# A change to a kernel

A Trainium2 kernel in raw Bass. Each change is traced through the code before it is run; then its result is given, and at the end why.

## The inputs

From the reference program:

~~~python
kernel_name = 'mk_gps_d1_gnn_r8_3eda02'
~~~

The reference program's inputs, by name, type and shape:

~~~text
x: float32 [6250, 256]
src: int32 [200000]
dst: int32 [200000]
L0_gnn_W: float32 [256, 256]
L0_gnn_att_src: float32 [8, 32]
L0_gnn_att_dst: float32 [8, 32]
L0_gnn_bias: float32 [256]
L0_mix_Wqkv: float32 [768, 256]
L0_mix_bqkv: float32 [768]
L0_mix_Wproj: float32 [256, 256]
L0_mix_bproj: float32 [256]
L0_mix_temperature: float32 [1, 8, 1, 1]
L0_ffn_gate_w: float32 [256, 16]
L0_ffn_gate_b: float32 [16]
L0_ffn_w1: float32 [16, 256, 512]
L0_ffn_b1: float32 [16, 512]
L0_ffn_w2: float32 [16, 512, 256]
L0_ffn_b2: float32 [16, 256]
L0_ffn_gamma: float32 [256]
L0_ffn_beta: float32 [256]
~~~

## The kernel

This version passes the check below. Parts that the changes do not touch are left out, as marked.

~~~python
from contextlib import ExitStack
import concourse.bass as bass
from concourse import mybir
F32 = mybir.dt.float32
BF16 = mybir.dt.bfloat16
I32 = mybir.dt.int32
U32 = mybir.dt.uint32
ALU = mybir.AluOpType
ACT = mybir.ActivationFunctionType
AXX = mybir.AxisListType.X
RMAX = bass.bass_isa.ReduceOp.max
P = 128
N = 6250
E = 200000
D = 256
H = 8
C = D // H
T = 50
NFULL = N // P
NREST = N - NFULL * P
BLOCKS = -(-N // P)
TILES_PER_CHUNK = 4
CHUNK = TILES_PER_CHUNK * P
CHUNKS = 392
STEPS = CHUNKS + BLOCKS - 1
ROW = D + H
V1 = C + 1
DIAGS = C // 2 + 1
HALF = H // 2
FEAT = (DIAGS - 1) * C
FCH = FEAT // P
WRAP = C + DIAGS - 1
NEXP, FF = 16, 512
SLOT_ROWS = 2 * P
# ... lines 35 to 45 left out
SLOPE = 0.2
PAD_DST = 1 << 20
# ... lines 48 to 50 left out
GW = GT4 * P
GROUPS_Q = -(-T // GT4)
# ... lines 53 to 55 left out
TQ = (GROUPS_Q + 1) * GT4
SCR = 3
FR = 8
# ... lines 59 to 62 left out
def wait(eng, sem, value):
    if isinstance(value, int) and value <= 0:
        return
    eng.wait_ge(sem, value)
# ... lines 67 to 97 left out
def gps_layer(nc, x, src, dst, gnn_W, att_src, att_dst, gnn_bias, Wqkv, bqkv, Wproj, bproj, temperature,
              gate_w, gate_b, w1, b1, w2, b2, gamma, beta, out):
    top = ExitStack()
    def sb(name, shape, dt=F32, ctx=None):
        return (ctx or top).enter_context(nc.sbuf_tensor(name, shape, dt))
    def ps(name, shape, ctx):
        return ctx.enter_context(nc.psum_tensor(name, shape, F32))
    def sem(name, ctx=None):
        return (ctx or top).enter_context(nc.semaphore(name))
    with top:
# ... lines 108 to 110 left out
        dst_pad = nc.dram_tensor("dst_pad", (CHUNKS, CHUNK), I32).ap()
        dst_bc = nc.dram_tensor("dst_bc", (4 * P, CHUNK), BF16).ap()
# ... lines 113 to 116 left out
        ident = sb("ident", [P, P])
        iota_row = sb("iota_row", [P, NEXP])
        iota_col = sb("iota_col", [P, 1])
        iota_neg = sb("iota_neg", [P, 1])
        ones = sb("ones", [P, P])
        valid = sb("valid", [P, T])
        iota_bf = sb("iota_bf", [P, P], BF16)
        adm_parts = sb("adm_parts", [P, T, 3, 2 * H], BF16)
        b_gnn = sb("b_gnn", [P, D])
        acc = sb("acc", [P, T, ROW])
# ... lines 127 to 136 left out
        sel_sum = sb("sel_sum", [P, FEAT], ctx=early)
# ... lines 138 to 140 left out
        HT = FEAT // 2
        GK = HT + 1
        G4 = 4
        SP_ = G4 * P
        dst_t = sb("dst_t", [P, SP_, TILES_PER_CHUNK], BF16, ctx=early)
        tables = sb("tables", [2 * C + 1, SP_], I32, ctx=early)
# ... lines 147 to 152 stand in the diff
        b_qkv = sb("b_qkv", [P, 3 * D], ctx=setup)
        ss_scale = sb("ss_scale", [P, 2 * H], ctx=setup)
        nrm_scale = sb("nrm_scale", [P, 2 * H], ctx=setup)
# ... lines 156 to 158 left out
        a_s = sb("a_s", [P, T, H], ctx=setup)
        meet = sb("meet", [P, FCH + 1, C], ctx=setup)
        tg_sb = [sb(f"tg_sb{i}", [P, GK + P + 1], ctx=setup) for i in range(2)]
        with ExitStack() as c:
# ... lines 163 to 169 left out
            pad_i = sb("pad_i", [P, CHUNK], I32, ctx=c)
            pad_s = sb("pad_s", [P, CHUNK], I32, ctx=c)
            iota_i = sb("iota_i", [P, P], I32, ctx=c)
            iota_ci = sb("iota_ci", [P, 1], I32, ctx=c)
            b1_raw = sb("b1_raw", [NEXP * FF // P, P], ctx=c)
# ... lines 175 to 180 stand in the diff
            x_zeroed = sem("x_zeroed", c)
            x_in = [sem(f"x_in{i}", c) for i in range(4)]
# ... lines 183 to 187 left out
            pads_set = sem("pads_set", c)
            scratch_out = sem("scratch_out", c)
# ... lines 190 to 200 left out
            block = c.enter_context(nc.Block())
            turns = []
            for kc in range(2):
# ... lines 204 to 206 left out
                for m in range(2):
                    turns.append((raw_p[:, m, kc * P:(kc + 1) * P], wp_t[:, kc, m * P:(m + 1) * P]))
# ... lines 209 to 214 stand in the diff
                    sp.dma_start(resid[:, q * n:(q + 1) * n, :],
                                 x[q * n * P:(q + 1) * n * P, :].rearrange("(t p) f -> p t f", p=P)).then_inc(x_in[q], 16)
                sp.dma_start(resid[0:NREST, NFULL, :], x[NFULL * P:N, :]).then_inc(x_rest_in, 16)
# ... lines 218 to 223 left out
                for h in range(H):
                    p0 = (h % 4) * C
# ... lines 226 to 238 stand in the diff
                lo = LIST_TILES * LIST_CHUNKS
                sp.dma_start(src_lists[:, lo:full, :], src[lo * CHUNK:full * CHUNK].rearrange("(a p u) -> p a u", p=P, u=u4)).then_inc(scratch_out, 16)
                sp.wait_ge(lists_padded, 16)
                sp.dma_start(src_lists[0:last, full:full + 1, :].rearrange("p a u -> p (a u)"),
                             src[full * CHUNK:E].rearrange("(p u) -> p u", u=u4)).then_inc(scratch_out, 16)
                sp.dma_start(slot_x[SPARE * SLOT_ROWS:(SPARE + 1) * SLOT_ROWS, :].rearrange("(t p) f -> p t f", p=P),
# ... lines 245 to 251 stand in the diff
            @block.gpsimd
            def _(pool):
                pool.memset(ident[:], 0.0)
                pool.memset(ones[:], 1.0)
                pool.memset(valid[:], 1.0)
                pool.iota(iota_i[:], [[1, P]], base=0, channel_multiplier=0)
                pool.iota(iota_ci[:], [[1, 1]], base=0, channel_multiplier=1).then_inc(iotas, 1)
                pool.drain()
                pool.affine_select(out=ident[:], in_=ident[:], compare_op=ALU.not_equal, fill=1.0, base=0,
                                   pattern=[[-1, P]], channel_multiplier=1).then_inc(ident_ready, 1)
                pool.affine_select(out=valid[:], in_=valid[:], compare_op=ALU.is_ge, fill=0.0, base=N - 1,
                                   pattern=[[-P, T]], channel_multiplier=-1)
# ... lines 264 to 269 stand in the diff
                dve.memset(att_bd[:], 0.0).then_inc(att_zeroed, 1)
                dve.memset(pad_s[:], 0).then_inc(pads_set, 1)
                dve.memset(pad_i[:], PAD_DST).then_inc(pads_set, 1)
                dve.memset(zrow[:], 0.0).then_inc(pads_set, 1)
# ... lines 274 to 279 left out
                dve.tensor_copy(iota_col[:], iota_ci[:])
                dve.tensor_scalar(iota_neg[:], iota_ci[:], -1.0, None, ALU.mult)
                dve.wait_ge(ident_ready, 1)
                for half in range(2):
                    dve.tensor_reduce(once[:, half * C:(half + 1) * C], ident[:].rearrange("p (j i) -> p i j", i=C), AXX, ALU.add)
# ... lines 285 to 289 left out
                base = once[:, 0:1]
                dve.tensor_tensor(sel_sum[:].rearrange("p (d i) -> p d i", i=C), once[:, 0:C].unsqueeze(1).broadcast_to([P, DIAGS - 1, C]),
                                  bass.AP(base.tensor, base.offset, [[base.ap[0][0], P], [1, DIAGS - 1], [1, C]]), ALU.add).then_inc(sel_built, 1)
                id4 = ident[:].rearrange("p (j a b) -> p j a b", j=HALF, a=2)
                far4 = sel_far[:].rearrange("p (j a b) -> p j a b", j=HALF, a=2)
# ... lines 295 to 306 stand in the diff
                dve.wait_ge(std_ready, 1)
                dve.reciprocal(rstd[:], rstd[:])
# ... lines 309 to 316 left out
            @block.tensor
            def _(pe):
                pe.wait_ge(ident_ready, 1)
                pe.wait_ge(sel_built, 1)
# ... lines 321 to 326 stand in the diff
                        pe.wait_ge(copied, n - 1)
                    pe.transpose(pt[n % 2][:, 0:P], a, ident[:]).then_inc(turned, 1)
                n = len(turns)
                pe.wait_ge(copied, n - 1)
                pe.transpose(pt[n % 2][:, 0:NEXP * FF // P], b1_raw[:], ident[0:NEXP * FF // P, 0:NEXP * FF // P]).then_inc(turned, 1)
                pe.wait_ge(copied, n)
                pe.wait_ge(att_in, 2 * H * 16)
                for m in range(2):
                    for kc in range(2):
                        mm = pe.matmul(pw[:, m * 2 * H:(m + 1) * 2 * H], gw_t[:, kc, m * P:(m + 1) * P], att_bd[:, kc, :],
                                       start=(kc == 0), stop=(kc == 1))
                mm.then_inc(watt_ready, 1)
            @block.scalar
            def _(act):
                for n, (_, b) in enumerate(turns):
                    act.wait_ge(turned, n + 1)
                    act.copy(b, pt[n % 2][:, 0:P]).then_inc(copied, 1)
                n = len(turns)
                act.wait_ge(turned, n + 1)
                act.copy(b1_t[:], pt[n % 2][:, 0:NEXP * FF // P]).then_inc(copied, 1)
                act.wait_ge(var_ready, 1)
                act.sqrt(rstd[:], rstd[:]).then_inc(std_ready, 1)
                act.wait_ge(watt_ready, 1)
                act.copy(w_cat[:, :, D:D + 2 * H], pw[:, 0:4 * H].rearrange("p (m a) -> p m a", m=2))
        def products(eng, feat, wrapped, u):
            base = wrapped[:, u, 0:1]
            whole = [base.ap[0][0], P]
            return eng.tensor_tensor(feat.rearrange("p (d i) -> p d i", i=C),
                                     bass.AP(base.tensor, base.offset, [whole, [0, DIAGS - 1], [1, C]]),
                                     bass.AP(base.tensor, base.offset, [whole, [1, DIAGS - 1], [1, C]]), ALU.mult)
        with ExitStack() as c:
            xn = [sb(f"xn{i}", [P, D], ctx=c) for i in range(2)]
            xt = [sb(f"xt{i}", [P, 2, P], ctx=c) for i in range(2)]
            row = [sb(f"row{i}", [P, ROW], ctx=c) for i in range(2)]
# ... lines 361 to 365 left out
            qst = [sb(f"qst{i}", [P, D], ctx=c) for i in range(2)]
            k1 = [sb(f"k1_{i}", [P, 2, P + 1], ctx=c) for i in range(2)]
# ... lines 368 to 377 stand in the diff
            p_row = ps("p_row", [P, 512], c)
            p_qk = ps("p_qk", [P, 512], c)
            p_v = ps("p_v", [P, 512], c)
            p_main = [ps(f"p_main{i}", [P, 512], c) for i in range(2)]
            p_tg = [ps(f"p_tg{i}", [P, 512], c) for i in range(2)]
            KV_UNITS = 5
            main_sb = [feat[0][:, g, :] for g in range(2)]
# ... lines 385 to 390 left out
            row_ready = sem("row_ready", c)
# ... lines 392 to 405 left out
            main_turned = sem("main_turned", c)
            mix_scaled = sem("mix_scaled", c)
            met = sem("met", c)
            block = c.enter_context(nc.Block())
            @block.scalar
            def _(act):
                def normalise(t, s):
                    act.activation(xn[s][:], resid[:, bass.ds(t, 1), :].rearrange("p a f -> p (a f)"), ACT.Identity,
                                   bias=nmr[:, bass.ds(t, 1)], scale=rstd[:, bass.ds(t, 1)]).then_inc(xn_ready, 1)
                def take_xt(t, s):
                    act.wait_ge(xt_in_psum, t + 1)
                    wait(act, projected, t - 1)
                    act.copy(xt[s][:], p_t[:, 0:D].rearrange("p (a b) -> p a b", a=2)).then_inc(xt_ready, 1)
                def body(t, s):
                    act.wait_ge(projected, t + 1)
                    wait(act, row_out[s], (t - s) * 8)
                    act.copy(row[s][:], p_row[:, 0:ROW])
                    act.copy(a_s[:, bass.ds(t, 1), :], p_row[:, D:D + H].unsqueeze(1))
                    act.copy(adm[:, bass.ds(t, 1), 0:H], p_row[:, ROW:ROW + H].unsqueeze(1)).then_inc(row_ready, 1)
# ... lines 425 to 432 left out
                    wait(act, summed, t - 1)
# ... lines 434 to 442 left out
                act.wait_ge(summed, T)
                for g in range(2):
# ... lines 445 to 450 stand in the diff
                for bank in p_main + p_tg:
                    pe.matmul(bank[:], zeros[:, 0:P], zeros[:], start=True, stop=False, skip_group_check=True)
                def add_sum(o, w, x):
                    return pe.matmul(o, w, x, start=False, stop=False, skip_group_check=True)
                def turn(t, s):
                    pe.wait_ge(xn_ready, t + 1)
                    wait(pe, xt_ready, t)
                    pe.transpose(p_t[:, 0:P], xn[s][:, 0:P], ident[:])
                    pe.transpose(p_t[:, P:D], xn[s][:, P:D], ident[:]).then_inc(xt_in_psum, 1)
                def sums(t, s):
# ... lines 461 to 466 left out
                    for u in range(H):
                        mm = add_sum(p_main[u // 4][(u % 4) * C:(u % 4 + 1) * C, :], vm[s][:, u * C:(u + 1) * C], feat[s][:, u, :])
                    mm.then_inc(summed, 1)
                def body(t, s):
                    pe.wait_ge(xt_ready, t + 1)
                    wait(pe, row_ready, t)
                    wait(pe, qkv_taken, t)
                    for o, lo, hi in ((p_row[:, 0:W_Q], 0, W_Q), (p_qk[:], W_Q, W_Q + 2 * D), (p_v[:, 0:D], W_Q + 2 * D, W_Q + 3 * D)):
                        for kc in range(2):
                            mm = pe.matmul(o, xt[s][:, kc, :], w_cat[:, kc, lo:hi], start=(kc == 0), stop=(kc == 1))
                    mm.then_inc(projected, 1)
# ... lines 478 to 489 left out
                for m in range(FCH):
                    mm = pe.transpose(p_v[:, m * P:(m + 1) * P], tg_sb[m // 2][:, (m % 2) * P:(m % 2 + 1) * P], ident[:])
                mm.then_inc(main_turned, 1)
# ... lines 493 to 496 left out
                for g in range(2):
                    mm = pe.matmul(p_t[0:C, g * P:(g + 1) * P], meet[:, FCH, :], w_far[:, g, :], start=False, stop=(g == 1), skip_group_check=True)
                mm.then_inc(met, 1)
            @block.vector
            def _(dve):
                dve.memset(zeros[:], 0.0).then_inc(zeroed, 1)
# ... lines 503 to 513 left out
                def body(t, s):
                    first = isinstance(t, int) and t == 0
                    dve.wait_ge(projected, t + 1)
                    wait(dve, masked, t - 1)
                    wait(dve, pool_feats, t - 1)
# ... lines 519 to 521 left out
                    if not first:
                        wait(dve, summed, t - 2)
# ... lines 524 to 537 left out
                    dve.tensor_tensor(kk[s][:, :, 0:C], qk[s][:, D:2 * D].rearrange("p (h e) -> p h e", h=H),
                                      inv[s][:, H:2 * H].unsqueeze(2).broadcast_to([P, H, C]), ALU.mult)
# ... lines 540 to 542 left out
                    wait(dve, summed, t - 1)
                    dve.tensor_copy(k1[s][:, :, 0:P].rearrange("p g (j e) -> p g j e", e=C), kk[s][:, :, 0:C].rearrange("p (g j) e -> p g j e", g=2))
                    dve.tensor_copy(kk[s][:, :, C:WRAP], kk[s][:, :, 0:WRAP - C]).then_inc(k_ready, 1)
                    dve.drain()
# ... lines 547 to 552 stand in the diff
                                      A_COEF, None, ALU.mult)
                for g in range(2):
# ... lines 555 to 557 left out
                for g in range(2):
                    dve.scalar_tensor_tensor(out=w_lin[:, g, :], in0=p_v[:, (2 * g + 1) * P:(2 * g + 2) * P], scalar=SCALE ** 2 * B_COEF,
                                             in1=head_ones[:], op0=ALU.mult, op1=ALU.mult)
                    dve.scalar_tensor_tensor(out=w_gram[:, g, :], in0=tg_sb[g][:, GK:GK + P], scalar=A_COEF, in1=head_ones[:],
# ... lines 562 to 567 stand in the diff
            def _(pool):
                def body(t, s):
                    pool.wait_ge(k_ready, t + 1)
                    wait(pool, q_out[s], (t - s) * 8)
                    pool.tensor_tensor(qst[s][:].rearrange("p (h e) -> p h e", h=H), qk[s][:, 0:D].rearrange("p (h e) -> p h e", h=H),
                                       inv[s][:, 0:H].unsqueeze(2).broadcast_to([P, H, C]), ALU.mult).then_inc(q_ready, 1)
                    wait(pool, summed, t - 1)
                    for u in range(KV_UNITS, H):
                        products(pool, feat[s][:, u, :], kk[s], u)
                    tail = tail1[s][:, :, 0:HT].rearrange("p g (a j i) -> p g a j i", j=HALF, a=2)
                    k4 = kk[s][:].rearrange("p (g j) e -> p g j e", g=2)
# ... lines 579 to 584 stand in the diff
                    sp.wait_ge(row_ready, t + 1)
                    sp.dma_start(node_rows[bass.ts(t, P), :], row[s][:]).then_inc(row_out[s], 16)
                    sp.wait_ge(q_ready, t + 1)
                    sp.dma_start(qn_dram[bass.ts(t, P), :], qst[s][:]).then_inc(q_out[s], 16)
                def with_lists(t, s):
                    body(t, s)
                    sp.dma_start(src_lists[:, bass.ts(t, LIST_CHUNKS), :],
                                 src[bass.ts(t, LIST_CHUNKS * CHUNK)].rearrange("(a p u) -> p a u", p=P, u=TILES_PER_CHUNK)).then_inc(lists_out, 16)
                pairs(sp, LIST_TILES, with_lists)
                for t in range(LIST_TILES, T):
                    body(t, t % 2)
                sp.wait_ge(lists_out, LIST_TILES * 16)
# ... lines 597 to 723 stand in the diff
            idx = [sb(f"idx{i}", [P, R, TC], I32, ctx=c) for i in range(2)]
            rows_g = sb("rows_g", [P, R, TC, ROW], ctx=c)
            msg = [sb(f"msg{i}", [P, TC, ROW], ctx=c) for i in range(2)]
# ... lines 727 to 736 left out
            feat = [sb(f"qfeat{i}", [P, GW], ctx=c) for i in range(FR)]
            y_t = q_gram
            p_m = [ps(f"p_m{i}", [P, 512], c) for i in range(2)]
            p_scr = [ps(f"p_scr{i}", [P, GW], c) for i in range(SCR)]
# ... lines 741 to 763 left out
            block = c.enter_context(nc.Block())
# ... lines 765 to 783 left out
            def bank(name):
                return p_scr[PIECES.index(name) % SCR]
            def bank_free(pe, n, name):
# ... lines 787 to 789 left out
                if old in by_act:
                    wait(pe, act_freed, act_count(n - back, old))
                else:
                    wait(pe, dve_freed, dve_count(n - back, old))
            def slot(name):
                return squared.index(name) % FR
            def slot_free(act, n, name):
                f = squared.index(name)
                old, back = (f - FR, 0) if f >= FR else (max(range(f, NF, FR)), 1)
                wait(act, feat_used, (n - back) * NF + (old + 1))
# ... lines 800 to 804 left out
            def _(pool):
                def last_use(ch):
                    return pool.value_load(first_row[0:1, bass.ds(ch - (R - 1), 1)], min_val=1, max_val=STEPS)
                def body(ch, q, j, done):
# ... lines 809 to 813 left out
                    for u in range(TC):
                        pool.indirect_dma_start(rows_g[:, j, u, :], None, node_rows,
                                                bass.IndirectOffsetOnAxis(ap=idx[q][:, j, u:u + 1], axis=0)).then_inc(gathered[j], 16)
# ... lines 817 to 827 left out
            def _(sp):
                def fetch(ch, q):
                    sp.dma_start(idx[q][:], src_lists[:, bass.ds(ch, R), :]).then_inc(idx_in[q], 16)
# ... lines 831 to 848 left out
            def _(act):
                def load(n):
                    act.dma_start(qs[:], qn_dram[bass.ts(n, GW), :].rearrange("(t p) f -> p t f", p=P)).then_inc(q_in, 16)
                def load_dst(s, q):
                    act.dma_start(dst_all[q][:].rearrange("p s e -> p (s e)"),
                                  dst_bc[bass.ds(s, R), :].rearrange("(a s) e -> a (s e)", a=1).broadcast_to([P, R * TC * P])).then_inc(dst_in[q], 16)
# ... lines 855 to 918 left out
            def _(dve):
# ... lines 920 to 1000 left out
            def _(pe):
                def block_of(s):
                    return pe.value_load(blk_row[0:1, bass.ds(s, 1)], min_val=0, max_val=T - 1)
                def spread(s, j, b):
                    wait(pe, logit_ready, s - 1)
                    pe.wait_ge(sel_t_ready, s + 1)
                    for u in range(TC):
                        mm = pe.matmul(p_e(j)[:, u * 6 * H:(u + 1) * 6 * H], sel_t[j][:, u * P:(u + 1) * P],
                                       adm_parts[:, bass.ds(b, 1), :, :].rearrange("p a r f -> p (a r f)"), start=True, stop=True)
                    mm.then_inc(dst_spread, 1)
                def aggregate(s, j):
# ... lines 1012 to 1014 left out
                    for u in range(TC):
                        mm = pe.matmul(p_m[j % 2][:, 0:ROW], sel[j][:, u, :], msg[j % 2][:, u, :], start=(u == 0), stop=(u == TC - 1))
                    mm.then_inc(msg_summed, 1)
                def turn_queries(n, g):
# ... lines 1019 to 1021 left out
                    for t in range(GT4):
                        mm = pe.transpose(bank(f"T{g}")[:, t * P:(t + 1) * P], qs[:, t, g * P:(g + 1) * P], ident[:])
# ... lines 1024 to 1054 left out
                def project(n, t2):
                    pe.wait_ge(y_scaled, n * 2 + 2)
                    bank_free(pe, n, f"O{t2}")
                    for a in range(2):
                        for m in range(2):
                            t = 2 * t2 + a
                            mm = pe.matmul(bank(f"O{t2}")[:, a * D:(a + 1) * D], y_t[m][:, t * P:(t + 1) * P], wp_t[:, m, :], start=(m == 0), stop=(m == 1))
# ... lines 1062 to 1120 left out
        PHASES, TP = 5, T // 5
# ... lines 1122 to 1129 left out
        with ExitStack() as c:
# ... lines 1131 to 1158 left out
            base = sb("base", [P, NEXP], ctx=c)
# ... lines 1160 to 1188 left out
            block = c.enter_context(nc.Block())
# ... lines 1190 to 1194 left out
            def _(sp):
                sp.dma_start(gw[:], gate_w.rearrange("(c k) e -> k c e", k=P)).then_inc(w_in, 16)
                sp.dma_start(gb[:], bcast_rows(gate_b, NEXP)).then_inc(w_in, 16)
                sp.dma_start(g_b[:], bcast_rows(gamma, D)).then_inc(w_in, 16)
                sp.dma_start(be_b[:], bcast_rows(beta, D)).then_inc(w_in, 16)
                sp.wait_ge(ends_ready, 1)
                for e in range(NEXP):
                    n = sp.value_load(offs_i[0:1, e:e + 1], min_val=e * EXP_TILES * SLOT_ROWS, max_val=e * EXP_TILES * SLOT_ROWS + N)
                    sp.dma_start(slot_x[bass.ds(n, SLOT_ROWS), :].rearrange("(p a) f -> p a f", p=P), zpad[:]).then_inc(padded, 16)
                sp.wait_ge(padded, NEXP * 16)
            @block.vector
            def _(dve):
# ... lines 1207 to 1358 left out
            def _(act):
                def body(u, s):
                    act.wait_ge(x_turned, u + 1)
                    wait(act, logits, u - 1)
                    act.copy(xt[s][:], p_x[s][:]).then_inc(xt_ready, 1)
                for u in range(T // 2):
                    if u % (TP // 2) == 0:
                        ph = u // (TP // 2)
                        act.wait_ge(var_ready, ph + 1)
                        act.sqrt(rs[:, ph * TP:(ph + 1) * TP], rs[:, ph * TP:(ph + 1) * TP]).then_inc(std_ready, 1)
                    body(u, u % 2)
                act.wait_ge(tops, 1)
                act.activation(top_w[:, :, 1:2], top_w[:, :, 1:2], ACT.Exp).then_inc(exps, 1)
            @block.tensor
            def _(pe):
                def turn(u, s):
                    pe.wait_ge(xl_ready, 2 * u + 2)
                    wait(pe, xt_ready, u - 1)
                    for a in range(2):
                        for k in range(2):
                            mm = pe.transpose(p_x[s][:, (2 * a + k) * P:(2 * a + k + 1) * P], xl[:, 2 * u + a, k * P:(k + 1) * P], ident[:])
                    mm.then_inc(x_turned, 1)
                def gate(u, s):
# ... lines 1382 to 1384 left out
                    for a in range(2):
                        t = 2 * u + a
                        col = t % TP * NEXP
                        for k in range(2):
                            mm = pe.matmul(p_l[t // TP % 2][:, col:col + NEXP], xt[s][:, (2 * a + k) * P:(2 * a + k + 1) * P], gw[:, k, :],
# ... lines 1390 to 1409 left out
                for k in range(2):
                    mm = pe.matmul(p_e[0:1, k * P:(k + 1) * P], ecol[:, k:k + 1], ident[:], start=True, stop=True)
                mm.then_inc(erow_in_psum, 1)
            @block.gpsimd
            def _(pool):
# ... lines 1415 to 1433 left out
        with ExitStack() as c:
# ... lines 1435 to 1456 left out
            block = c.enter_context(nc.Block())
# ... lines 1458 to 1460 left out
            def _(sp):
                def body(t, s):
                    e = sp.value_load(exp_row[0:1, bass.ds(t, 1)], min_val=0, max_val=NEXP - 1)
                    q = sp.value_load(tile_row[0:1, bass.ds(t, 1)], min_val=0, max_val=SPARE)
                    wait(sp, x_turned, t - WR + 1)
                    sp.dma_start(xs[s][:], slot_x[bass.ts(q, SLOT_ROWS), :].rearrange("(p a) f -> p a f", a=HALVES)).then_inc(x_in[s], 16)
                    wait(sp, y_ready, t - WR + 1)
                    sp.dma_start(wa[s][:], w1v[:, bass.ds(e, 1), :, :].rearrange("k a c f -> k (a c) f")).then_inc(w_in[s], 16)
                    sp.dma_start(ba[s][:], b1_cols[bass.ds(e, 1), :, :].rearrange("a p c -> p (a c)")).then_inc(w_in[s], 16)
                    sp.dma_start(wb[s][:], w2v[:, bass.ds(e, 1), :, :].rearrange("k a c f -> k (a c) f")).then_inc(w_in[s], 16)
                    sp.dma_start(bb[s][:], b2[bass.ds(e, 1), :].broadcast_to([P, D])).then_inc(w_in[s], 16)
                ring(sp, SLOT_TILES, WR, body)
# ... lines 1473 to 1475 left out
            def _(pe):
                def turn(t, s):
                    pe.wait_ge(x_in[s], (t - s) * (16 // WR) + 16)
                    wait(pe, xt_ready, t)
                    for k in range(2):
                        for a in range(HALVES):
                            mm = pe.transpose(p_x[:, k * SLOT_ROWS + a * P:k * SLOT_ROWS + (a + 1) * P],
# ... lines 1483 to 1511 left out
            def _(act):
                def body(t, s):
                    act.wait_ge(hidden, t + 1)
                    act.wait_ge(w_in[s], w_loaded(t, s))
                    wait(act, y_in_psum, t - 1)
                    for m in range(KF):
                        a = act.activation(ht[s % 2][:, m, :], p_h[s % 2][:, m * SLOT_ROWS:(m + 1) * SLOT_ROWS], ACT.Relu, bias=ba[s][:, m:m + 1])
                    a.then_inc(ht_ready, 1)
                ring(act, SLOT_TILES, WR, body)
            @block.vector
            def _(dve):
                def turned(t, s):
                    dve.wait_ge(x_turned, t + 1)
                    wait(dve, hidden, t - 1)
                    dve.tensor_copy(xst[s % 2][:].rearrange("p k r -> p (k r)"), p_x[:]).then_inc(xt_ready, 1)
                def body(t, s):
                    if not (isinstance(t, int) and t >= SLOT_TILES - 2):
                        turned(t + 2, (s + 2) % WR)
                    dve.wait_ge(y_in_psum, t + 1)
                    dve.wait_ge(w_in[s], w_loaded(t, s))
                    wait(dve, y_out[s % 2], (t - s % 2) * 8)
                    dve.tensor_tensor(ysb[s % 2][:], p_y[s % 2][:].rearrange("p (a f) -> p a f", a=HALVES),
                                      bb[s][:].unsqueeze(1).broadcast_to([P, HALVES, D]), ALU.add).then_inc(y_ready, 1)
                turned(0, 0)
                turned(1, 1)
                ring_peeled(dve, SLOT_TILES, WR, body)
            @block.gpsimd
            def _(pool):
                def body(t, s):
                    pool.wait_ge(y_ready, t + 1)
                    pool.dma_start(slot_y[bass.ts(t, SLOT_ROWS), :].rearrange("(p a) f -> p a f", a=HALVES), ysb[s][:]).then_inc(y_out[s], 16)
                pairs(pool, SLOT_TILES, body)
                for s in range(2):
                    pool.wait_ge(y_out[s], SLOT_TILES // 2 * 16)
# ... lines 1546 to 1561 left out
            def _(pool):
                for t in range(BLOCKS):
                    wait(pool, ya_used, t - YR + 1)
                    for k in range(2):
                        pool.indirect_dma_start(ya[t % YR][0:rows(t), k, :], None, slot_y,
                                                bass.IndirectOffsetOnAxis(ap=y_places[0:rows(t), k, t:t + 1], axis=0)).then_inc(y_in[t % YR], 16)
            @block.scalar
            def _(act):
                for i, g in enumerate(groups):
                    act.wait_ge(var_ready, i + 1)
                    act.sqrt(rs[:, g[0]:g[-1] + 1], rs[:, g[0]:g[-1] + 1]).then_inc(std_ready, 1)
# ... lines 1573 to 1612 left out
            def _(sp):
                for t in range(BLOCKS):
                    n = P if t < NFULL else NREST
                    sp.wait_ge(ready, t + 1)
                    sp.dma_start(out[t * P:t * P + n, :], xl[0:n, t, :]).then_inc(stored, 16)
                sp.wait_ge(stored, BLOCKS * 16)
# ... lines 1619 to 1639 left out
~~~

## The check

Each version is built for the chip and then run in the instruction-level simulator with its race detector on. The run must end, and the outputs must be finite and agree with the reference within bounds. A version can fail by a data race, a semaphore race, a deadlock, NaN or inf, wrong values, a read of memory that it has not written, or a refusal by the build. The simulator fills memory that was never written with NaN and refuses most reads of bytes that still belong to an earlier tile.

## Change 1, to the kernel above

~~~diff
--- before.py
+++ after.py
@@ -147,6 +147,7 @@
         blk_row = tables[0:1, :]
         need_row = tables[C:C + 1, :]
         first_row = tables[2 * C:2 * C + 1, 0:CHUNKS]
+        acc_flat = acc[:].rearrange("p t f -> p (t f)")
         setup = ExitStack()
         adm = sb("adm", [P, T, 2 * H], ctx=setup)
         w_cat = sb("w_cat", [P, 2, 2 * D + 2 * D + 2 * H], ctx=setup)
@@ -175,6 +176,37 @@
             b1_t = sb("b1_t", [P, NEXP * FF // P], ctx=c)
             st6 = sb("st6", [P, T, 6], ctx=c)
             once = sb("once", [P, 2 * C], ctx=c)
+            fd = sb("fd", [1, CHUNKS], I32, ctx=c)
+            fdf = sb("fdf", [1, CHUNKS], ctx=c)
+            ci = sb("ci", [1, CHUNKS], I32, ctx=c)
+            cf = sb("cf", [1, CHUNKS], ctx=c)
+            scol = sb("scol", [P, G4], ctx=c)
+            cmp = sb("cmp", [P, G4, CHUNKS], ctx=c)
+            ccol = sb("ccol", [P, G4], ctx=c)
+            bcol = sb("bcol", [P, G4], ctx=c)
+            b128 = sb("b128", [P, G4], ctx=c)
+            cidx = sb("cidx", [P, G4], I32, ctx=c)
+            needcol = sb("needcol", [P, G4], ctx=c)
+            d_rows = [sb(f"d_rows{i}", [P, CHUNK], I32, ctx=c) for i in range(G4)]
+            d_f = sb("d_f", [P, CHUNK], ctx=c)
+            d_bf = [sb(f"d_bf{i}", [P, CHUNK], BF16, ctx=c) for i in range(G4)]
+            p_g = ps("p_g", [P, 512], c)
+            p_b = ps("p_b", [P, 512], c)
+            p_need = ps("p_need", [P, 512], c)
+            p_d = ps("p_d", [P, 512], c)
+            first_in = sem("first_in", c)
+            chunk_nr = sem("chunk_nr", c)
+            dst_padded = sem("dst_padded", c)
+            g_ready = sem("g_ready", c)
+            g_spread = sem("g_spread", c)
+            b_ready = sem("b_ready", c)
+            b_turned = sem("b_turned", c)
+            rows_in = [sem(f"rows_in{i}", c) for i in range(G4)]
+            rows_ready = sem("rows_ready", c)
+            rows_turned = sem("rows_turned", c)
+            lists_ready = sem("lists_ready", c)
+            rows_taken = sem("rows_taken", c)
+            dst_out = sem("dst_out", c)
             p_meet = ps("s1_pmeet", [P, 512], c)
             pt = [ps(f"s1_pt{i}", [P, 512], c) for i in range(2)]
             pw = ps("s1_pw", [P, 512], c)
@@ -209,6 +241,16 @@
                     turns.append((raw_w[:, m, kc * P:(kc + 1) * P], gw_t[:, kc, m * P:(m + 1) * P]))
             @block.sync
             def _(sp):
+                full = E // CHUNK
+                rest = E - full * CHUNK
+                sp.dma_start(fd[:, 0:full], dst[0:full * CHUNK].rearrange("(c b) -> c b", b=CHUNK)[:, 0:1].rearrange("c a -> a c"),
+                             allow_slow_non_contiguous=True).then_inc(first_in, 16)
+                sp.dma_start(fd[:, full:full + 1], dst[full * CHUNK:full * CHUNK + 1].unsqueeze(0)).then_inc(first_in, 16)
+                sp.dma_start(dst_pad[0:full, :], dst[0:full * CHUNK].rearrange("(a b) -> a b", b=CHUNK)).then_inc(dst_padded, 16)
+                sp.dma_start(dst_pad[full:full + 1, 0:rest], dst[full * CHUNK:E].unsqueeze(0)).then_inc(dst_padded, 16)
+                sp.wait_ge(pads_set, 3)
+                sp.dma_start(dst_pad[full:full + 1, rest:CHUNK], pad_i[0:1, 0:CHUNK - rest]).then_inc(dst_padded, 16)
+                sp.dma_start(dst_pad[full + 1:CHUNKS, :], pad_i[0:CHUNKS - full - 1, :]).then_inc(dst_padded, 16)
                 sp.wait_ge(x_zeroed, 1)
                 for q in range(4):
                     n = NFULL // 4
@@ -226,13 +268,6 @@
                     for k, a in enumerate((att_src, att_dst)):
                         sp.dma_start(att_bd[p0:p0 + C, h // 4, k * H + h:k * H + h + 1],
                                      a[h:h + 1, :].rearrange("a c -> c a")).then_inc(att_in, 16)
-                sp.wait_ge(pads_set, 3)
-                full = E // CHUNK
-                rest = E - full * CHUNK
-                sp.dma_start(dst_pad[0:full, :], dst[0:full * CHUNK].rearrange("(a b) -> a b", b=CHUNK)).then_inc(scratch_out, 16)
-                sp.dma_start(dst_pad[full:full + 1, 0:rest], dst[full * CHUNK:E].unsqueeze(0)).then_inc(scratch_out, 16)
-                sp.dma_start(dst_pad[full:full + 1, rest:CHUNK], pad_i[0:1, 0:CHUNK - rest]).then_inc(scratch_out, 16)
-                sp.dma_start(dst_pad[full + 1:CHUNKS, :], pad_i[0:CHUNKS - full - 1, :]).then_inc(scratch_out, 16)
                 u4 = TILES_PER_CHUNK
                 last = rest // u4
                 sp.dma_start(src_lists[:, full:CHUNKS, :], pad_s[:, 0:(CHUNKS - full) * u4].rearrange("p (a u) -> p a u", u=u4)).then_inc(lists_padded, 16)
@@ -245,7 +280,11 @@
                              zrow[:].unsqueeze(1).broadcast_to([P, SLOT_ROWS // P, D])).then_inc(scratch_out, 16)
                 for t in range(T, TQ):
                     sp.dma_start(qn_dram[t * P:(t + 1) * P, :], zrow[:]).then_inc(scratch_out, 16)
-                sp.wait_ge(scratch_out, (7 + TQ - T) * 16)
+                sp.wait_ge(scratch_out, (3 + TQ - T) * 16)
+                for g in range(G4):
+                    sp.wait_ge(rows_taken, g + 1)
+                    sp.dma_start(dst_bc[g * P:(g + 1) * P, :], d_bf[g][:]).then_inc(dst_out, 16)
+                sp.wait_ge(dst_out, G4 * 16)
                 sp.wait_ge(copied, len(turns) + 1)
                 sp.dma_start(b1_cols.rearrange("e p c -> p e c"), b1_t[:].rearrange("p (e c) -> p e c", e=NEXP)).then_inc(b1_out, 16)
                 sp.wait_ge(b1_out, 16)
@@ -264,6 +303,11 @@
                 for ap, vec, n in ((b_qkv, bqkv, 3 * D), (b_proj, bproj, D), (b_gnn, gnn_bias, D)):
                     pool.dma_start(ap[:], bcast_rows(vec, n)).then_inc(b_in, 16)
                 pool.dma_start(temp_b[:], bcast_rows(temperature.rearrange("a h b c -> (a h b c)"), H)).then_inc(b_in, 16)
+                pool.iota(ci[:], [[1, CHUNKS]], base=0, channel_multiplier=0).then_inc(chunk_nr, 1)
+                pool.wait_ge(dst_padded, 4 * 16)
+                pool.wait_ge(b_ready, 1)
+                for g in range(G4):
+                    pool.indirect_dma_start(d_rows[g][:], None, dst_pad, bass.IndirectOffsetOnAxis(ap=cidx[:, g:g + 1], axis=0)).then_inc(rows_in[g], 16)
             @block.vector
             def _(dve):
                 dve.memset(resid[:, NFULL:T, :], 0.0).then_inc(x_zeroed, 1)
@@ -295,12 +339,57 @@
                 for a in range(2):
                     dve.tensor_tensor(far4[:, :, a, :], id4[:, :, 0, :], id4[:, :, 1, :], ALU.add)
                 dve.tensor_tensor(meet[:, FCH, :], once[:, 0:C], once[:, DIAGS - 1:DIAGS - 1 + C], ALU.add)
-                for t in range(T):
+                dve.memset(acc_flat[:, 2 * H * FEAT:T * ROW], 0.0)
+                dve.memset(fd[:, E // CHUNK + 1:CHUNKS], PAD_DST)
+                dve.drain()
+                dve.wait_ge(first_in, 2 * 16)
+                dve.wait_ge(chunk_nr, 1)
+                dve.tensor_scalar(fd[:], fd[:], P.bit_length() - 1, None, ALU.arith_shift_right)
+                dve.tensor_copy(cf[:], ci[:])
+                for g in range(G4):
+                    dve.tensor_scalar(scol[:, g:g + 1], iota_col[:], float(g * P), None, ALU.add)
+                dve.drain()
+                dve.tensor_copy(fdf[:], fd[:])
+                dve.drain()
+                dve.tensor_tensor(fdf[:], fdf[:], cf[:], ALU.add).then_inc(g_ready, 1)
+                dve.wait_ge(g_spread, 1)
+                for g in range(G4):
+                    dve.tensor_scalar(cmp[:, g, 1:CHUNKS], p_g[:, 1:CHUNKS], scol[:, g:g + 1], None, ALU.is_le)
+                dve.drain()
+                dve.tensor_reduce(ccol[:], cmp[:, :, 1:CHUNKS], AXX, ALU.add)
+                dve.drain()
+                dve.tensor_copy(cidx[:], ccol[:])
+                dve.tensor_tensor(bcol[:], scol[:], ccol[:], ALU.subtract)
+                dve.tensor_scalar(needcol[:], ccol[:], 1.0, None, ALU.add)
+                dve.tensor_copy(first_row, fdf[:])
+                dve.drain()
+                dve.tensor_scalar(b128[:], bcol[:], float(P), None, ALU.mult).then_inc(b_ready, 1)
+                def stats(t):
                     if t % (NFULL // 4) == 0 and t < NFULL:
                         dve.wait_ge(x_in[t // (NFULL // 4)], 16)
                     if t == NFULL:
                         dve.wait_ge(x_rest_in, 16)
                     dve.bn_stats(st6[:, t, :], resid[:, t, :])
+                for t in range(NFULL // 4):
+                    stats(t)
+                dve.wait_ge(b_turned, 1)
+                dve.tensor_scalar(blk_row, p_b[0:1, :], float(T - 1), None, ALU.min)
+                dve.tensor_copy(need_row, p_need[C:C + 1, :])
+                for g in range(G4):
+                    dve.wait_ge(rows_in[g], 16)
+                    wait(dve, rows_turned, g)
+                    dve.drain()
+                    dve.tensor_copy(d_f[:], d_rows[g][:])
+                    dve.drain()
+                    dve.tensor_scalar(d_f[:], d_f[:], b128[:, g:g + 1], float(P), ALU.subtract, ALU.min).then_inc(rows_ready, 1)
+                    dve.drain()
+                    dve.tensor_scalar(d_bf[g][:].rearrange("c (u p) -> c u p", u=TILES_PER_CHUNK),
+                                      d_f[:].rearrange("c (p u) -> c u p", u=TILES_PER_CHUNK), -1.0, None, ALU.max).then_inc(rows_taken, 1)
+                    dve.wait_ge(rows_turned, g + 1)
+                    dve.tensor_scalar(dst_t[:, g * P:(g + 1) * P, :].rearrange("p s u -> p u s"), p_d[:].rearrange("p (u s) -> p u s", u=4),
+                                      -1.0, None, ALU.max).then_inc(lists_ready, 1)
+                for t in range(NFULL // 4, T):
+                    stats(t)
                 dve.drain()
                 moments(dve, mv, st6)
                 dve.tensor_scalar(rstd[:], mv[:, :, 1], LN_EPS, None, ALU.add).then_inc(var_ready, 1)
@@ -321,6 +410,20 @@
                 for m in range(FCH):
                     mm = pe.transpose(p_meet[:, m * C:(m + 1) * C], sel_sum[0:C, m * P:(m + 1) * P], ident[0:C, 0:C])
                 mm.then_inc(meet_turned, 1)
+                pe.wait_ge(g_ready, 1)
+                pe.matmul(p_g[:, 0:CHUNKS], ones[0:1, :], fdf[:], start=True, stop=True).then_inc(g_spread, 1)
+                pe.wait_ge(b_ready, 1)
+                for g in range(G4):
+                    for bank, at, col in ((p_b, 0, bcol), (p_need, C, needcol)):
+                        mm = pe.matmul(bank[at:at + 1, g * P:(g + 1) * P], col[:, g:g + 1], ident[:], start=True, stop=True)
+                mm.then_inc(b_turned, 1)
+                for g in range(G4):
+                    pe.wait_ge(rows_ready, g + 1)
+                    wait(pe, lists_ready, g)
+                    d3 = d_f[:].rearrange("c (p u) -> c u p", u=TILES_PER_CHUNK)
+                    for u in range(TILES_PER_CHUNK):
+                        mm = pe.transpose(p_d[:, u * P:(u + 1) * P], d3[:, u, :], ident[:])
+                    mm.then_inc(rows_turned, 1)
                 pe.wait_ge(w_in, 5 * 16)
                 for n, (a, _) in enumerate(turns):
                     if n >= 2:
@@ -368,10 +471,14 @@
             km = [sb(f"km{i}", [P, D], ctx=c) for i in range(2)]
             vm = [sb(f"vm{i}", [P, D], ctx=c) for i in range(2)]
             kk = [sb(f"kk{i}", [P, H, WRAP], ctx=c) for i in range(2)]
-            acc_flat = acc[:].rearrange("p t f -> p (t f)")
             feat = [acc_flat[:, i * H * FEAT:(i + 1) * H * FEAT].rearrange("p (u f) -> p u f", u=H) for i in range(2)]
             tail1 = [sb(f"ktail{i}", [P, 2, FEAT // 2 + 1], ctx=c) for i in range(2)]
             zeros = sb("zeros", [P, 512], ctx=c)
+            gmax = sb("gmax", [P, H], ctx=c)
+            gmax_all = sb("gmax_all", [P, H], ctx=c)
+            shift = sb("shift", [P, T, H], ctx=c)
+            gmax_part = sem("gmax_part", c)
+            gmax_ready = sem("gmax_ready", c)
             vmask = sb("vmask", [P, T], ctx=c)
             mask = [sb(f"mask{i}", [P, 1], ctx=c) for i in range(2)]
             p_t = ps("p_t", [P, 512], c)
@@ -445,6 +552,11 @@
                     act.copy(main_sb[g], p_main[g][:])
                     a = act.copy(tg_sb[g][:], p_tg[g][:, 0:GK + P + 1])
                 a.then_inc(sums_ready, 1)
+                for i in range(H):
+                    act.copy(feat[1][:, i, :], zeros[:])
+                act.wait_ge(main_turned, 1)
+                for i in range(H):
+                    act.copy(feat[0][:, i, :], zeros[:])
             @block.tensor
             def _(pe):
                 pe.wait_ge(zeroed, 1)
@@ -547,6 +659,8 @@
                 ring_peeled(dve, T, 2, body)
                 dve.wait_ge(summed, T - 2)
                 features(T - 1, 1, range(KV_UNITS)).then_inc(dve_feats, 1)
+                dve.wait_ge(row_ready, T)
+                dve.tensor_reduce(gmax[:], a_s[:].rearrange("p t h -> p h t"), AXX, ALU.max).then_inc(gmax_part, 1)
                 dve.wait_ge(main_turned, 1)
                 for g, bank in enumerate((p_row, p_qk)):
                     dve.tensor_scalar(mix_w[:, :, HALF * g:HALF * (g + 1), :], bank[:].rearrange("p (m j e) -> p m j e", m=FCH, j=HALF),
@@ -562,6 +676,17 @@
                                              op0=ALU.mult, op1=ALU.mult)
                     dve.tensor_scalar(k_col[:, g:g + 1], tg_sb[g][:, GK + P:GK + P + 1], SCALE ** 2 * B_COEF, None, ALU.mult)
                     dve.tensor_scalar(v_col[:, g:g + 1], tg_sb[g][:, HT:HT + 1], SCALE ** 4 * C_COEF, None, ALU.mult)
+                dve.wait_ge(gmax_ready, 1)
+                dve.tensor_tensor(shift[:], adm[:, :, 0:H], gmax_all[:].unsqueeze(1).broadcast_to([P, T, H]), ALU.add)
+                dve.drain()
+                dve.scalar_tensor_tensor(out=adm[:, :, H:2 * H], in0=shift[:], scalar=SLOPE, in1=shift[:], op0=ALU.mult, op1=ALU.max)
+                dve.drain()
+                for part in range(3):
+                    dve.tensor_copy(adm_parts[:, :, part, :], adm[:])
+                    dve.drain()
+                    if part < 2:
+                        dve.tensor_tensor(adm[:], adm[:], adm_parts[:, :, part, :], ALU.subtract)
+                        dve.drain()
                 dve.wait_ge(met, 1)
                 dve.tensor_scalar(mix_w[0:C, 0, :, :], p_t[0:C, 0:H * C].rearrange("p (h e) -> p h e", h=H), -0.25, None, ALU.mult)
             @block.gpsimd
@@ -579,6 +704,8 @@
                     pool.tensor_tensor(tail[:, :, 0, :, :], k4[:, :, :, 0:C], k4[:, :, :, DIAGS - 1:WRAP], ALU.mult)
                     pool.tensor_copy(tail[:, :, 1, :, :], k4[:, :, :, 0:C]).then_inc(pool_feats, 1)
                 pairs(pool, T, body)
+                pool.wait_ge(gmax_part, 1)
+                pool.partition_all_reduce(gmax_all[:], gmax[:], P, RMAX).then_inc(gmax_ready, 1)
             @block.sync
             def _(sp):
                 def body(t, s):
@@ -597,127 +724,6 @@
                 for s in range(2):
                     sp.wait_ge(row_out[s], T // 2 * 16)
                     sp.wait_ge(q_out[s], T // 2 * 16)
-        with ExitStack() as c:
-            fd = sb("fd", [1, CHUNKS], I32, ctx=c)
-            fdf = sb("fdf", [1, CHUNKS], ctx=c)
-            ci = sb("ci", [1, CHUNKS], I32, ctx=c)
-            cf = sb("cf", [1, CHUNKS], ctx=c)
-            scol = sb("scol", [P, G4], ctx=c)
-            cmp = sb("cmp", [P, G4, CHUNKS], ctx=c)
-            ccol = sb("ccol", [P, G4], ctx=c)
-            bcol = sb("bcol", [P, G4], ctx=c)
-            b128 = sb("b128", [P, G4], ctx=c)
-            cidx = sb("cidx", [P, G4], I32, ctx=c)
-            needcol = sb("needcol", [P, G4], ctx=c)
-            d_rows = [sb(f"d_rows{i}", [P, CHUNK], I32, ctx=c) for i in range(G4)]
-            d_f = sb("d_f", [P, CHUNK], ctx=c)
-            d_bf = [sb(f"d_bf{i}", [P, CHUNK], BF16, ctx=c) for i in range(G4)]
-            gmax = sb("gmax", [P, H], ctx=c)
-            gmax_all = sb("gmax_all", [P, H], ctx=c)
-            shift = sb("shift", [P, T, H], ctx=c)
-            p_g = ps("p_g", [P, 512], c)
-            p_b = ps("p_b", [P, 512], c)
-            p_need = ps("p_need", [P, 512], c)
-            p_d = ps("p_d", [P, 512], c)
-            first_in = sem("first_in", c)
-            chunk_nr = sem("chunk_nr", c)
-            g_ready = sem("g_ready", c)
-            g_spread = sem("g_spread", c)
-            b_ready = sem("b_ready", c)
-            b_turned = sem("b_turned", c)
-            rows_in = [sem(f"rows_in{i}", c) for i in range(G4)]
-            rows_ready = sem("rows_ready", c)
-            rows_turned = sem("rows_turned", c)
-            lists_ready = sem("lists_ready", c)
-            rows_taken = sem("rows_taken", c)
-            dst_out = sem("dst_out", c)
-            gmax_part = sem("gmax_part", c)
-            gmax_ready = sem("gmax_ready", c)
-            block = c.enter_context(nc.Block())
-            @block.sync
-            def _(sp):
-                sp.dma_start(fd[:], dst_pad[:, 0:1].rearrange("c a -> a c"), allow_slow_non_contiguous=True).then_inc(first_in, 16)
-                for g in range(G4):
-                    sp.wait_ge(rows_taken, g + 1)
-                    sp.dma_start(dst_bc[g * P:(g + 1) * P, :], d_bf[g][:]).then_inc(dst_out, 16)
-                sp.wait_ge(dst_out, G4 * 16)
-            @block.gpsimd
-            def _(pool):
-                pool.iota(ci[:], [[1, CHUNKS]], base=0, channel_multiplier=0).then_inc(chunk_nr, 1)
-                pool.wait_ge(gmax_part, 1)
-                pool.partition_all_reduce(gmax_all[:], gmax[:], P, RMAX).then_inc(gmax_ready, 1)
-                pool.wait_ge(b_ready, 1)
-                for g in range(G4):
-                    pool.indirect_dma_start(d_rows[g][:], None, dst_pad, bass.IndirectOffsetOnAxis(ap=cidx[:, g:g + 1], axis=0)).then_inc(rows_in[g], 16)
-            @block.vector
-            def _(dve):
-                dve.tensor_reduce(gmax[:], a_s[:].rearrange("p t h -> p h t"), AXX, ALU.max).then_inc(gmax_part, 1)
-                dve.wait_ge(first_in, 16)
-                dve.wait_ge(chunk_nr, 1)
-                dve.tensor_scalar(fd[:], fd[:], P.bit_length() - 1, None, ALU.arith_shift_right)
-                dve.tensor_copy(cf[:], ci[:])
-                for g in range(G4):
-                    dve.tensor_scalar(scol[:, g:g + 1], iota_col[:], float(g * P), None, ALU.add)
-                dve.drain()
-                dve.tensor_copy(fdf[:], fd[:])
-                dve.drain()
-                dve.tensor_tensor(fdf[:], fdf[:], cf[:], ALU.add).then_inc(g_ready, 1)
-                dve.wait_ge(g_spread, 1)
-                for g in range(G4):
-                    dve.tensor_scalar(cmp[:, g, 1:CHUNKS], p_g[:, 1:CHUNKS], scol[:, g:g + 1], None, ALU.is_le)
-                dve.drain()
-                dve.tensor_reduce(ccol[:], cmp[:, :, 1:CHUNKS], AXX, ALU.add)
-                dve.drain()
-                dve.tensor_copy(cidx[:], ccol[:])
-                dve.tensor_tensor(bcol[:], scol[:], ccol[:], ALU.subtract)
-                dve.tensor_scalar(needcol[:], ccol[:], 1.0, None, ALU.add)
-                dve.tensor_copy(first_row, fdf[:])
-                dve.drain()
-                dve.tensor_scalar(b128[:], bcol[:], float(P), None, ALU.mult).then_inc(b_ready, 1)
-                dve.wait_ge(gmax_ready, 1)
-                dve.tensor_tensor(shift[:], adm[:, :, 0:H], gmax_all[:].unsqueeze(1).broadcast_to([P, T, H]), ALU.add)
-                dve.memset(acc[:], 0.0)
-                dve.drain()
-                dve.scalar_tensor_tensor(out=adm[:, :, H:2 * H], in0=shift[:], scalar=SLOPE, in1=shift[:], op0=ALU.mult, op1=ALU.max)
-                dve.drain()
-                for part in range(3):
-                    dve.tensor_copy(adm_parts[:, :, part, :], adm[:])
-                    dve.drain()
-                    if part < 2:
-                        dve.tensor_tensor(adm[:], adm[:], adm_parts[:, :, part, :], ALU.subtract)
-                        dve.drain()
-                dve.wait_ge(b_turned, 1)
-                dve.tensor_scalar(blk_row, p_b[0:1, :], float(T - 1), None, ALU.min)
-                dve.tensor_copy(need_row, p_need[C:C + 1, :])
-                for g in range(G4):
-                    dve.wait_ge(rows_in[g], 16)
-                    wait(dve, rows_turned, g)
-                    dve.drain()
-                    dve.tensor_copy(d_f[:], d_rows[g][:])
-                    dve.drain()
-                    dve.tensor_scalar(d_f[:], d_f[:], b128[:, g:g + 1], float(P), ALU.subtract, ALU.min).then_inc(rows_ready, 1)
-                    dve.drain()
-                    dve.tensor_scalar(d_bf[g][:].rearrange("c (u p) -> c u p", u=TILES_PER_CHUNK),
-                                      d_f[:].rearrange("c (p u) -> c u p", u=TILES_PER_CHUNK), -1.0, None, ALU.max).then_inc(rows_taken, 1)
-                    dve.wait_ge(rows_turned, g + 1)
-                    dve.tensor_scalar(dst_t[:, g * P:(g + 1) * P, :].rearrange("p s u -> p u s"), p_d[:].rearrange("p (u s) -> p u s", u=4),
-                                      -1.0, None, ALU.max).then_inc(lists_ready, 1)
-            @block.tensor
-            def _(pe):
-                pe.wait_ge(g_ready, 1)
-                pe.matmul(p_g[:, 0:CHUNKS], ones[0:1, :], fdf[:], start=True, stop=True).then_inc(g_spread, 1)
-                pe.wait_ge(b_ready, 1)
-                for g in range(G4):
-                    for bank, at, col in ((p_b, 0, bcol), (p_need, C, needcol)):
-                        mm = pe.matmul(bank[at:at + 1, g * P:(g + 1) * P], col[:, g:g + 1], ident[:], start=True, stop=True)
-                mm.then_inc(b_turned, 1)
-                for g in range(G4):
-                    pe.wait_ge(rows_ready, g + 1)
-                    wait(pe, lists_ready, g)
-                    d3 = d_f[:].rearrange("c (p u) -> c u p", u=TILES_PER_CHUNK)
-                    for u in range(TILES_PER_CHUNK):
-                        mm = pe.transpose(p_d[:, u * P:(u + 1) * P], d3[:, u, :], ident[:])
-                    mm.then_inc(rows_turned, 1)
         setup.close()
         TC = TILES_PER_CHUNK
         with ExitStack() as c:
~~~

### Trace

1. The hunks, in order.
 - `acc_flat` moves up beside `tables`.
 - The setup scope gains `fd`, `fdf`, `ci`, `cf`, `scol`, `cmp`, `ccol`, `bcol`, `b128`, `cidx`, `needcol`, `d_rows`, `d_f`, `d_bf`, four PSUM banks and sixteen semaphores, `dst_padded` among them.
 - SP: `fd` now comes from `dst`; the `dst_pad` writes move first and count on `dst_padded`; the `scratch_out` count falls from 7 to 3 plus TQ-T; the `dst_bc` stores are added.
 - Pool: iota `ci` and four indirect gathers.
 - DVE: a memset of the tail of `acc`, the whole table chain, and `stats` split at t=12.
 - PE: the table matmuls and turns, before the weight turns.
 - Second scope: `gmax`, `gmax_all`, `shift` and two semaphores; ACT zeroes both halves of `feat`; DVE and Pool do the gmax and `adm_parts` work.
 - The old third scope goes, with its full `memset(acc[:], 0.0)`.

2. PSUM in setup: `p_g`, `p_b`, `p_need`, `p_d`, `p_meet`, two `pt` and `pw` make eight tensors. Each [P, 512] fp32 is 2 KiB, one bank, and there are eight banks. Could an outer scope hold a ninth? The second scope already allocates `p_t`, `p_row`, `p_qk`, `p_v`, two `p_main` and two `p_tg`, also eight, so nothing outside holds a bank. Setup fits exactly on the printed lines.

3. SBUF in setup grows by four rows of 1568 bytes, `cmp` 6272, `d_rows` 8192, `d_f` 2048, `d_bf` 4096 and small columns: about 27 KB. The second scope grows by `shift`, 1600 bytes, plus 64. The full totals cannot be formed because many allocations are left out. The large known pieces are `acc` at 52800 and `resid` at about 51200 bytes; with the other visible tensors they leave ample room below 208 KiB.

4. `fd` contents. full = 200000 // 512 = 390 and rest = 320. The first DMA fills columns 0..389 from [390, 1] turned to [1, 390]. The second fills column 390 from `dst[199680:199681]`. DVE memsets `fd[:, 391:392]` to PAD_DST. The three ranges are disjoint and cover 392. Does the shift read it too early? `dve.drain()` orders the memset and `dve.wait_ge(first_in, 2 * 16)` covers both DMAs at their full total. The old source `dst_pad[391, 0]` was PAD_DST as well, so the values agree.

5. `dst_pad`. Four DMAs write rows 0..389, row 390 columns 0..319, row 390 columns 320..511, and row 391. The pad sources wait `pads_set` 3; DVE's three increments precede everything it waits for here. Pool gathers after `pool.wait_ge(dst_padded, 4 * 16)`, the full count of all four. The Trainium skill's DMA page says only the full count proves that the data landed, and this wait uses it. `ccol` sums 391 comparisons, so the index is at most 391, inside `dst_pad`.

6. `scratch_out`. The seven fixed increments were four for `dst_pad`, two for `src_lists` and one for `slot_x`. Removing four leaves three. `lists_padded` is separate. The new constant agrees.

7. DVE and PE table chain. PE waits `ident_ready` first; Pool's drain before that increment covers `ones`. Then `g_ready` covers `fdf`, written after `cf` and a drain. DVE waits `g_spread` before reading `p_g`. `bcol`, `needcol` and `cidx` precede a drain, and `b_ready` sits on the following `b128` write, so PE and Pool see them complete. `b_turned` is on the last of eight matmuls. The groups in `p_b` have one matmul each at columns g*128, so a cleared bit loses no sum. `need_row` reads partition 32, where `at` = C put the output.

8. Loop over g. At g=0, DVE waits `rows_in[0]` 16, writes `d_f` and increments `rows_ready` to 1; PE transposes `d_f` into `p_d` and increments `rows_turned` to 1; DVE reads `p_d` and increments `lists_ready` to 1. At g=2, DVE overwrites `d_f` only after `rows_turned` 2, and PE overwrites `p_d` only after `lists_ready` 2. At g=3 the totals reach 4. `d_bf[g]` is distinct per g, and SP stores it after `rows_taken` g+1. SP ends with `dst_out` 64 before the scope frees the buffers.

9. Is there a cycle across the moved waits? DVE needs `x_in[0]` before the g loop; SP issues the x loads before its `rows_taken` wait. SP then needs DVE, PE and Pool. Pool needs `b_ready` and `dst_padded`, both produced earlier. PE enters the table work before `w_in`, and ACT's `turned` waits come after that. SP's `copied` wait is after the `dst_bc` stores. Every arrow points forward. Lines 274-279 and 309-316 carry no printed dependency back.

10. `stats`: t = 0..11 waits `x_in[0]`; t = 12, 24 and 36 wait the other quarters; t = 48 waits `x_rest_in`; t = 49 follows. All fifty entries of `st6` are written before the drain and `moments`.

11. Zeroing `acc`. T*ROW = 50*264 = 13200. H*FEAT = 8*512 = 4096, so `feat` occupies 0..8191, and the DVE memset covers 8192..13199. ACT's eight 512-wide copies clear each of `feat[1]` and `feat[0]`. There is no gap.

12. Are those ACT writes safe? `feat[1]` was last read by PE in `sums(49, 1)`; `act.wait_ge(summed, T)` precedes, and the increment is on that trip's last feature matmul. Matmuls complete in program order per the Trainium skill's TensorE page. DVE's and Pool's writes into `feat[1]` precede those matmuls. `feat[0]` holds `main_sb` in its first two rows, which PE consumes before `main_turned`. The reads of `main_sb` are in lines left out, but DVE takes `p_row` and `p_qk` straight after `main_turned`, so that increment stands after the use. The later visible readers use `tg_sb`, `p_v`, `meet` and `w_far`. ACT waits `main_turned`, then clears. `zeros` was written before `zeroed`, on which PE and hence `summed` depend.

13. Gmax. ACT's copies into `a_s` and `adm` end in `row_ready` each trip, so DVE's wait for T=50 covers every column. The increment is on the third copy of a strict FIFO engine. `gmax_part` releases Pool after its `pairs` loop, and `gmax_ready` releases DVE. Pool touches only SBUF. The `shift` and `adm` steps keep their drains, including the one formerly after the `acc` memset. DVE's later `met` wait needs only earlier DVE work and PE, so the insertion makes no cycle.

14. Does the second scope damage earlier results? `dst_t` and `tables` belong to `early`, live across setup and the second scope, and no printed line there writes them. `acc`'s tail is likewise untouched, since `feat` stops at 8191.

15. Weighing. Counts, coverage, banks and handshakes close. The riskiest new access is ACT's zeroing of `feat[0]` over `main_sb`, closed by `act.wait_ge(main_turned, 1)` on the printed lines; unseen readers and exact SBUF use leave a small residue. The forecast is that the version passes.

Verdict before the run: it passes the check (chance of passing: 86 in 100).

### Result

The version passed the check. It also gave the right result on a Trainium2 chip.

## Why change 1 passed

A near version failed with a data race:

~~~text
RaceCondition: Single-core race (core 0)
READ(fd) without proper synchronization with prior op WRITE(fd) which is DVE instruction #26, but this READ is only synchronized with DVE instructions through #16.
Prior Instruction I-172 : DVE Memset out=[dt.int32@fd_set+391:[[392, 1], [1, 1]]] mode=Const constant=1048576 
Current Instruction I-175 : DVE TensorScalarPtr wait:S[chunk_nr]>=1 out=[dt.int32@fd_set:[[392, 1], [1, 392]]] in=[dt.int32@fd_set:[[392, 1], [1, 392]], 7] op0=AluOpType.arith_shift_right reverse0=False op1=AluOpType.bypass reverse1=False apply_transpose=False is_tensor_scalar_addr=False is_scalar_tensor_tensor=False is_tensor_tensor_scan=False negate_second_output=False 
~~~

From that version to this one:

~~~diff
--- before.py
+++ after.py
@@ -341,5 +341,6 @@
                 dve.tensor_tensor(meet[:, FCH, :], once[:, 0:C], once[:, DIAGS - 1:DIAGS - 1 + C], ALU.add)
                 dve.memset(acc_flat[:, 2 * H * FEAT:T * ROW], 0.0)
-                dve.memset(fd[:, CHUNKS - 1:CHUNKS], PAD_DST)
+                dve.memset(fd[:, E // CHUNK + 1:CHUNKS], PAD_DST)
+                dve.drain()
                 dve.wait_ge(first_in, 2 * 16)
                 dve.wait_ge(chunk_nr, 1)
~~~

The easiest place to break is the one-column pad of `fd`. In the changed code `dve.memset(fd[:, E // CHUNK + 1:CHUNKS], PAD_DST)` writes column 391, and the next DVE access is the in-place shift over all 392 columns. The `dve.drain()` after the memset orders the pair. The wait on `first_in` for 32 covers the two DMAs that fill columns 0 to 390, and neither semaphore wait covers the memset.

The near version has no such drain. Its message names the pair: I-172, a memset at `fd_set+391`, and I-175, the `arith_shift_right`, which is synchronized only through DVE #16 while the memset is #26. The changed bound is no difference, since `CHUNKS - 1` and `E // CHUNK + 1` are both 391. Only the drain decides.

The rule comes from the message, and the Trainium skill's VectorE page agrees: program order does not make a same-engine read after write safe. In the kernel before the change, `fd` came whole from `dst_pad` by one DMA under `first_in`, so no DVE write preceded the shift. The near version on a chip is not run.

The trace in hindsight. The forecast was right. Step 4 decided it: it asked whether the shift reads `fd` too early and closed that with the drain, the line the near version lacks. Recounted: sixteen semaphores, 390 + 1 + 1 = 392 columns, 3 + TQ - T increments, 8192 + 5008 = 13200 elements of `acc`.

Step 3 ("ample room") rested on allocations left out; step 9 on unprinted waits; step 12 inferred the reads of `main_sb` before `main_turned` from left-out PE lines. The pass settles for the build and simulator that space suffices, that no cycle exists, and that the zeroing of `feat[0]` is ordered. The chip run gave the right result too.

To carry over. When a buffer filled by DMA alone gains a VectorE memset of its tail, check that a drain or semaphore orders that memset before the next VectorE instruction reading the buffer; the DMA's own wait does not cover it when, as here, the DMA is issued without waiting for the memset.
